# A change to a kernel

A Trainium2 kernel in raw Bass for eight cores. Each change is traced through the code before it is run; then its result is given, and at the end why.

## The inputs

The reference program's inputs, by name, type and shape, before any split over the cores:

~~~text
x: float32 [32, 64, 256]
ctx_2048: float32 [32, 64, 256]
L0_xattn_gamma: float32 [64]
L0_xattn_beta: float32 [64]
L0_xattn_Wq: float32 [512, 64]
L0_xattn_bq: float32 [512]
L0_xattn_Wkv: float32 [1024, 64]
L0_xattn_bkv: float32 [1024]
L0_xattn_Wo: float32 [64, 512]
L0_xattn_bo: float32 [64]
L1_xattn_ln1_w: float32 [256]
L1_xattn_ln1_b: float32 [256]
L1_xattn_ln2_w: float32 [256]
L1_xattn_ln2_b: float32 [256]
L1_xattn_maa_x: float32 [256]
L1_xattn_maa_w: float32 [256]
L1_xattn_maa_k: float32 [256]
L1_xattn_maa_v: float32 [256]
L1_xattn_maa_r: float32 [256]
L1_xattn_maa_g: float32 [256]
L1_xattn_maa_w1: float32 [256, 160]
L1_xattn_maa_w2: float32 [5, 32, 256]
L1_xattn_time_decay: float32 [256]
L1_xattn_decay_w1: float32 [256, 64]
L1_xattn_decay_w2: float32 [64, 256]
L1_xattn_faaaa: float32 [32, 8, 1]
L1_xattn_Wr: float32 [256, 256]
L1_xattn_Wk: float32 [256, 256]
L1_xattn_Wv: float32 [256, 256]
L1_xattn_Wg: float32 [256, 256]
L1_xattn_Wo: float32 [256, 256]
L1_xattn_gn_w: float32 [256]
L1_xattn_gn_b: float32 [256]
L1_xattn_fmaa_k: float32 [256]
L1_xattn_fmaa_r: float32 [256]
L1_xattn_fWk: float32 [256, 256]
L1_xattn_fWr: float32 [256, 256]
L1_xattn_fWv: float32 [256, 256]
~~~

## The kernel

This version passes the check below. Parts that the changes do not touch are left out, as marked.

~~~python
import numpy as np
import concourse.bass as bass
from concourse import mybir
from concourse.alu_op_type import AluOpType as ALU
from contextlib import ExitStack
from typing import Callable, NamedTuple
FP32 = mybir.dt.float32
FR = mybir.dt.float32r
BF16 = mybir.dt.bfloat16
ACT = mybir.ActivationFunctionType
CORES = 8
B_ALL, L, C = 32, 64, 256
B = B_ALL // CORES
P = 128
PAIRS = B // 2
CC = 64
HP = 4
H = 2 * HP
QT = C // P
UNITS = B * HP
T = B * L
TT = T // P
CT = C // P
HS = 8
MAA = 5
MD = 32
DD = 64
EPS = 1e-5
VECTORS = ["ln1_w", "ln1_b", "ln2_w", "ln2_b", "maa_x", "maa_w", "maa_k", "maa_v", "maa_r", "maa_g",
           "time_decay", "faaaa", "gn_w", "gn_b", "fmaa_k", "fmaa_r"]
SQUARES = ["Wr", "Wk", "Wv", "Wg", "Wo", "fWk", "fWr", "fWv"]
# ... lines 32 to 38 stand in the diff
    at, out = 0, {}
    for name, width in fields:
        out[name] = (at, width)
# ... lines 42 to 46 left out
def build(nc, dram):
    with ExitStack() as es:
        def sb(name, shape, dtype=FP32):
# ... lines 50 to 52 left out
        shared = Shared(nc, es, sb, sem)
        first = attention(nc, sb, sem, shared, dram)
        second = rwkv(nc, sb, sem, shared, dram)
# ... lines 56 to 82 left out
class Shared:
    def __init__(self, nc, es, sb, sem):
        self.psum = es.enter_context(nc.psum_tensor("psum", [P, 8 * 512], FP32))
        self.banks = [self.psum[:, b * 512:(b + 1) * 512] for b in range(8)]
        self.params = sb("params_sb", [P, WIDTH])
        self.X = sb("X", [P, PAIRS, C])
        self.ident = sb("ident", [P, P])
        self.eps = sb("eps", [P, 1])
# ... lines 91 to 93 left out
        self.norm1 = Norm(sb, sem, "time")
# ... lines 95 to 102 left out
        self.low_product = sem("low_product")
    def par(self, name, *dims):
        at, width = OFF[name]
        v = self.params[:, at:at + width]
        return v.rearrange("p (a b) -> p a b", a=dims[0]) if dims else v
    def keep_clock(self, nc, bank, n):
        for _ in range(n):
            nc.tensor.matmul(bank[:, :], self.idle[:, 0:P], self.idle[:, :], start=True, stop=True)
class Norm:
    def __init__(self, sb, sem, name):
# ... lines 113 to 116 left out
        self.xa = sb("xa_" + name, [P, CT, B, L + 1])
# ... lines 118 to 123 left out
        self.turned = sem("turned_" + name)
        self.affine_done = sem("affine_done_" + name)
        self.state_in = sem("state_in_" + name)
        self.diff_done = sem("diff_done_" + name)
    def moments(self, nc, dve, X, j):
        nc.vector.bn_stats(self.stat[:, j, :], X[:, j, :]).then_inc(self.stats_done, 1)
        dve.wait_ge(self.stats_done, j + 1)
        nc.vector.bn_aggr(self.mom[:, j, :], self.stat[:, j, :]).then_inc(self.moments_done, 1)
    def inverse_std(self, nc, act, eps, j):
        act.wait_ge(self.moments_done, j + 1)
        nc.scalar.activation(self.rstd[:, j:j + 1], self.mom[:, j, 1:2], ACT.Ln, bias=eps[:, 0:1])\
            .then_inc(self.log_done, 1)
        act.wait_ge(self.log_done, j + 1)
        nc.scalar.activation(self.rstd[:, j:j + 1], self.rstd[:, j:j + 1], ACT.Exp, scale=-0.5)\
            .then_inc(self.rstd_done, 1)
    def normalise(self, nc, dve, X, j):
        dve.wait_ge(self.rstd_done, j + 1)
        nc.vector.tensor_scalar(self.xh[:, j, :], X[:, j, :], self.mom[:, j, 0:1], self.rstd[:, j:j + 1],
                                ALU.subtract, ALU.mult).then_inc(self.normalised, 1)
    def turn(self, nc, pe, banks, ident, tokens):
        for j in tokens:
            pe.wait_ge(self.normalised, j + 1)
            for c in range(CT):
                ins = nc.tensor.transpose(banks[c][:, j * P:(j + 1) * P], self.xh[:, j, c * P:(c + 1) * P],
                                          ident[:, :])
                if j == tokens[-1]:
                    ins.then_inc(self.turned, 1)
    def tokens_before(self, c, tokens):
        return by_sample(self.sx[:, c, :])[:, tokens, :], self.xa[:, c, tokens, 0:L], self.xa[:, c, tokens, 1:L + 1]
    def affine(self, nc, act, banks, weight, bias, samples, done=0):
        for c in range(CT):
            act.wait_ge(self.turned, done + c + 1)
            nc.scalar.activation(self.xa[:, c, samples, 1:L + 1], by_sample(banks[c][:, 0:T])[:, samples, :],
# ... lines 157 to 163 stand in the diff
def by_sample(t):
    return t.rearrange("p (b l) -> p b l", l=L)
PAIR_SAMPLES = [slice(0, 2), slice(2, 4)]
def low_inputs(nc, dve, shared, pair):
    N1 = shared.norm1
    samples, done = PAIR_SAMPLES[pair], CT * pair
    for c in range(CT):
        N1.diff(nc, dve, c, samples, done)
    for c in range(CT):
        dve.wait_ge(N1.diff_done, done + c + 1)
        difference, _, token = N1.tokens_before(c, samples)
        nc.vector.scalar_tensor_tensor(by_sample(shared.xx[:, c, :])[:, samples, :], difference,
                                       shared.par("maa_x")[:, c:c + 1], token, ALU.mult, ALU.add)\
            .then_inc(shared.low_input, 1)
def low_products(nc, pe, shared, pair, low_banks):
    maa_w1 = shared.par("maa_w1", CT)
    for bank, cols in zip(low_banks, (slice(0, P), slice(P, P + MD))):
        for ci in range(CT):
            pe.wait_ge(shared.low_input, CT * pair + ci + 1)
            ins = nc.tensor.matmul(bank, maa_w1[:, ci, cols], shared.xx[:, ci, pair * P:(pair + 1) * P],
                                   start=ci == 0, stop=ci == CT - 1)
        ins.then_inc(shared.low_product, 1)
def attention(nc, sb, sem, shared, dram):
    banks, X, ident, norm1 = shared.banks, shared.X, shared.ident, shared.norm1
# ... lines 188 to 195 left out
    HALF = [slice(0, CC), slice(CC, P)]
# ... lines 197 to 219 left out
    turned = banks[4:6]
# ... lines 221 to 229 left out
    def both_scores(g):
        first = shared.psum[:, 4 * (g % 2) * C:4 * (g % 2 + 1) * C]
# ... lines 232 to 266 left out
    probs_ready = sem("probs_ready")
# ... lines 268 to 289 left out
        for half in range(2):
# ... lines 291 to 299 left out
    def gpsimd(pool):
        pool.wait_ge(loaded0[2], 16)
        nc.gpsimd.tensor_copy(ident[:, :], par0("ident")).then_inc(ident_copied, 1)
        def normalise(g, h):
            s = g % 2
            pool.wait_ge(recip_ready, 2 * g + h + 1)
            for q in range(QT):
                n = 2 * h + q
                row = probs[:, g % PROBS, h, q, :]
                nc.gpsimd.tensor_scalar(row, row, recip[:, s, n:n + 1], 1.0, ALU.mult, ALU.mult)\
                    .then_inc(norm_ready, 1)
        for g in range(UNITS):
# ... lines 312 to 327 left out
            if g > UNITS // 2 and g % 2:
                per_unit = HS // (UNITS // 4)
                first = (g - UNITS // 2) // 2 * per_unit
# ... lines 331 to 333 left out
    def vector(dve):
# ... lines 335 to 372 left out
        def invert_sums(g, h):
            s, cols = g % 2, slice(2 * h, 2 * h + 2)
            dve.wait_ge(probs_ready, 4 * g + 2 * h + 2)
            nc.vector.reciprocal(recip[:, s, cols], sums[:, s, cols]).then_inc(recip_ready, 1)
        def take(kind, n):
            bank = product_banks(kind, n)
# ... lines 379 to 383 left out
            elif kind == "ln":
                dve.wait_ge(norm1.turned, CT)
                nc.vector.tensor_scalar(norm1.xa[:, 1, PAIR_SAMPLES[0], 1:L + 1], by_sample(bank[1][:, 0:P]),
                                        shared.par("ln1_w")[:, 1:2], shared.par("ln1_b")[:, 1:2], ALU.mult, ALU.add)\
                    .then_inc(norm1.affine_done, 1)
            else:
                dve.wait_ge(z_full, n + 1)
                nc.vector.tensor_copy(z[:, n, 1, :, :], by_head(bank[1])).then_inc(z_by_dve, 1)
        def take_pT(g):
# ... lines 393 to 395 left out
            nc.vector.tensor_copy(row_half(g, 1), blocks(turned[1])).then_inc(pT_by_dve, 1)
        def add_residual(m, part):
            i, s = divmod(m, 2)
            rows = HALF[s]
            if part == 0:
                dve.wait_ge(attended, HP * (m + 1))
                nc.vector.scalar_tensor_tensor(X[rows, i, :], acc[s][0:CC], out_bias[rows, 0:1], X[rows, i, :],
                                               ALU.add, ALU.add).then_inc(first_added, 1)
            else:
                dve.wait_ge(first_added, m + 1)
                nc.vector.tensor_tensor(X[rows, i, :], acc[s][CC:P], X[rows, i, :], ALU.add)\
                    .then_inc(residual_added, 1)
# ... lines 408 to 413 left out
        nc.vector.tensor_tensor(out_bias[:, :], par0("bo"), bias_out, ALU.add).then_inc(out_bias_ready, 1)
# ... lines 415 to 421 left out
        for g in range(UNITS):
# ... lines 423 to 425 left out
            if g in IN_SLOT:
                take(*IN_SLOT[g])
# ... lines 428 to 449 stand in the diff
            act.dma_start(p0[:, cols], dram["params0_dram"][:, cols]).then_inc(loaded0[part], 16)
        act.preload_act_table_set("natural_log_exp_and_others")
        act.wait_ge(eps_set, 1)
        act.wait_ge(gn_vars, 1)
        nc.scalar.activation(rstd[:, :], block_var, ACT.Ln, bias=shared.eps[:, 0:1]).then_inc(gn_log, 1)
        act.wait_ge(gn_log, 1)
        nc.scalar.activation(rstd[:, :], rstd[:, :], ACT.Exp, scale=-0.5).then_inc(gn_rstd, 1)
        act.wait_ge(qk_folded, 1)
        nc.scalar.activation(wqk[:, :, 0, :], qk_fold[0], ACT.Copy, scale=SCALE).then_inc(wqk_by_act, 1)
        act.wait_ge(qq_bias_ready, 2)
        def exps(g, h):
# ... lines 461 to 464 left out
            for q in range(QT):
                n = 2 * h + q
                nc.scalar.activation(probs[:, g % PROBS, h, q, :], scores(g, h)[:, q * C:(q + 1) * C], ACT.Exp,
                                     bias=neg_max[:, s, n:n + 1], accum_out=sums[:, s, n:n + 1])\
                    .then_inc(probs_ready, 1)
        def take(kind, n):
            bank = product_banks(kind, n)
# ... lines 472 to 476 left out
            elif kind == "ln":
                act.wait_ge(norm1.turned, CT)
                nc.scalar.activation(norm1.xa[:, 0, PAIR_SAMPLES[0], 1:L + 1], by_sample(bank[0][:, 0:P]),
                                     ACT.Identity, scale=shared.par("ln1_w")[:, 0:1],
                                     bias=shared.par("ln1_b")[:, 0:1]).then_inc(norm1.affine_done, 1)
            else:
                act.wait_ge(z_full, n + 1)
                nc.scalar.copy(z[:, n, 0, :, :], by_head(bank[0])).then_inc(z_by_act, 1)
        def take_pT(g):
# ... lines 486 to 488 left out
            nc.scalar.copy(row_half(g, 0), blocks(turned[0])).then_inc(pT_by_act, 1)
# ... lines 490 to 500 left out
        for g in range(UNITS):
# ... lines 502 to 504 left out
            if 0 < g < UNITS - 1:
                exps(g + 1, 0)
            if g in IN_SLOT:
                take(*IN_SLOT[g])
            if 0 < g < UNITS - 1:
# ... lines 510 to 517 stand in the diff
        pe.wait_ge(loaded0[0], 16)
        pe.wait_ge(stats_done, 2 * PAIRS)
        nc.tensor.matmul(block_mean, block, moments[:, :, 0], start=True, stop=True).then_inc(gn_means, 1)
        shared.keep_clock(nc, turned[1], 2)
        pe.wait_ge(loaded0[1], 16)
        for v in range(HP):
            for h, copy in HALF_PAIRS:
                ins = nc.tensor.matmul(qk_fold[h][HALF[copy], v, :], wq[HALF[h], v, :], wk[HALF[h], v, :],
                                       start=True, stop=True)
        ins.then_inc(qk_folded, 1)
        pe.wait_ge(gn_offsets, 3)
        nc.tensor.matmul(block_var, block, spread[:, :], start=True, stop=True).then_inc(gn_vars, 1)
        for v in range(HP):
            for rows in HALF:
                ins = nc.tensor.matmul(bias_fold[rows, v, :], wk[:, v, :], bq[:, v, :], start=True, stop=True)
        ins.then_inc(bias_folded, 1)
        shared.keep_clock(nc, turned[1], 6)
        def wait_taken(kind, n):
            if kind == "ln":
                pe.wait_ge(norm1.affine_done, CT)
# ... lines 538 to 540 left out
        def product(kind, n):
            bank = product_banks(kind, n)
            if kind == "qq":
# ... lines 544 to 548 left out
                for s in range(2):
                    ins = nc.tensor.matmul(bank[s][:, 0:C], wqk[HALF[s], v, :, :], xn[HALF[s], p, :],
                                           start=True, stop=True)
                ins.then_inc(qq_full, 1)
            elif kind == "ln":
                norm1.turn(nc, pe, bank, ident, [0])
            else:
# ... lines 556 to 558 left out
                for k in range(QT):
                    ins = nc.tensor.matmul(bank[k][:, :], cd[HALF[k], n, k * P:(k + 1) * P], wz[HALF[k], :, :, :],
                                           start=True, stop=True)
                ins.then_inc(z_full, 1)
        def score(g):
# ... lines 564 to 574 left out
            for q in range(QT):
                for h in range(2):
                    ins = nc.tensor.matmul(scores(g, h)[:, q * C:(q + 1) * C],
# ... lines 578 to 580 left out
        def turn(g):
            if g == 0:
                pe.wait_ge(ident_copied, 1)
                wait_taken("z", 0)
            else:
                pe.wait_ge(pT_by_act, g)
                pe.wait_ge(pT_by_dve, g)
            if g in IN_SLOT:
                wait_taken(*IN_SLOT[g])
            for h in range(2):
                pe.wait_ge(norm_ready, 4 * g + 2 * h + 2)
                for k in range(QT):
                    for q in range(QT):
                        for r, rows in enumerate(HALF):
                            ins = nc.tensor.transpose(blocks(turned[r])[:, (h * QT + k) * QT + q, :],
                                                      probs[rows, g % PROBS, h, q, k * P:(k + 1) * P],
                                                      ident[rows, rows])
            ins.then_inc(turned_ready, 1)
        def attend(g):
            m, v = divmod(g, HP)
            if g == 0:
                pe.wait_ge(qq_by_dve, HP)
            if v == 0:
                pe.wait_ge(z_by_act, m + 1)
                pe.wait_ge(z_by_dve, m + 1)
                if m > 1:
                    pe.wait_ge(residual_added, m - 1)
            pe.wait_ge(pT_by_act, g + 1)
            pe.wait_ge(pT_by_dve, g + 1)
            for k in range(QT):
                for h in range(2):
                    ins = nc.tensor.matmul(acc[m % 2][HALF[h]], z[:, m, k, 2 * v + h, :], pT[:, g % 2, h, k, :],
                                           start=v == 0 and k == 0, stop=v == HP - 1 and k == QT - 1,
                                           skip_group_check=True)
            ins.then_inc(attended, 1)
# ... lines 616 to 626 left out
        for v in range(HP):
            for h, copy in HALF_PAIRS:
                ins = nc.tensor.matmul(z_fold[h][HALF[copy], v, :], wv[HALF[h], v, :], wo[HALF[h], v, :],
                                       start=True, stop=True)
        ins.then_inc(z_folded, 1)
        score(1)
        pe.wait_ge(probs_ready, 4)
# ... lines 634 to 640 left out
        for g in range(UNITS):
            m, v = divmod(g, HP)
            if g + 2 < UNITS:
                score(g + 2)
            if g in IN_SLOT:
# ... lines 646 to 671 stand in the diff
    low1 = sb("low1", [P, T])
    low2 = sb("low2", [MD, T])
    xj = [sb(f"xj{j}", [P, CT, T]) for j in range(MAA)]
    dh = sb("dh", [DD, T])
    we = sb("we", [P, CT, T])
    r, k, v1, g, uk, own, yd, sq, rstd = (
        sb(n, [P, CT, T]) for n in ("r", "k", "v1", "g", "uk", "own", "yd", "sq", "group_rstd"))
    vhi, vlo = (sb(n, [P, CT, T], FR) for n in ("vhi", "vlo"))
# ... lines 680 to 682 left out
    s = sb("s", [P, RING, T])
    rs = sb("rs", [P, RING, T])
    spread_copy = sb("spread_copy", [P, 2, T])
# ... lines 686 to 692 stand in the diff
             "rs_by_pool", "rs_by_dve", "rs_summed", "squared", "group_var", "group_log", "group_rstd",
             "scaled", "gated", "output_product", "residual_added", "affine_by_dve",
             "key_input", "receptance_input", "key_product",
             "key_relu", "key_squared", "receptance_product", "receptance_tanh", "value_product", "value_gated",
             "output_ready", "stored"]
# ... lines 698 to 710 stand in the diff
    v_banks = [bank[2], bank[3]]
    var_bank = [banks[5][:, 0:T], banks[5][:, T:2 * T]]
    output_bank = [bank[2], bank[3]]
    key_bank, receptance_bank = [bank[4], bank[5]], [bank[0], bank[1]]
# ... lines 715 to 721 stand in the diff
    KV_BY_POOL = (3, 6, 9, 12)
    SPREADS = [0, 1, 3, 2, 4, 6, 5, 7, 9, 8, 10, 12, 11, 13, 14, 15]
    def spread_bank(n):
        return v_banks[SPREADS.index(n) % VRING]
    def kv_before(n):
        return sum(1 for m in range(n + 1) if m not in KV_BY_POOL)
    def wait_spread_taken(engine, n):
        if n in KV_BY_POOL:
            engine.wait_ge(S["spread_copied"], KV_BY_POOL.index(n) + 1)
        else:
            engine.wait_ge(S["kv_by_dve"], kv_before(n))
    def count(step, group):
        return sum(1 for n in range(step + 1) if (n in RS_BY_DVE) == group)
# ... lines 735 to 744 stand in the diff
        for b in range(TT):
            sp.wait_ge(S["output_ready"], sum(1 for piece in VALUES if piece[0] <= b))
# ... lines 747 to 756 stand in the diff
            pool.wait_ge(S["spread_copied"], at + 1)
            pool.wait_ge(S["k_taken"], c + 1)
            nc.gpsimd.tensor_tensor(a[:, n, :, 1:L], by_sample(spread_copy[:, at % 2, :])[:, :, 0:L - 1],
                                    by_sample(k[:, c, :])[:, :, 0:L - 1], ALU.mult).then_inc(S["kv_by_pool"], 1)
        for n, (c, t) in enumerate(STEPS):
# ... lines 762 to 770 left out
            nc.gpsimd.tensor_tensor(rs[:, n % RING, :], r[:, c, :], s[:, n % RING, :], ALU.mult)\
                .then_inc(S["rs_by_pool"], 1)
    def vector(dve):
        def mixed(dst, N, weight, c, done, samples):
            nc.vector.scalar_tensor_tensor(by_sample(dst[:, c, :])[:, samples, :],
                                           by_sample(N.sx[:, c, :])[:, samples, :],
# ... lines 777 to 810 stand in the diff
                .then_inc(S["v_low"], 1)
        def ruk(c):
            dve.wait_ge(S["r_taken"], c + 1)
            nc.vector.scalar_tensor_tensor(uk[:, c, :], k[:, c, :], vec["faaaa"][:, c:c + 1], r[:, c, :],
                                           ALU.mult, ALU.mult).then_inc(S["ruk_ready"], 1)
        def own_part(c):
            dve.wait_ge(S["ruk_summed"], c + 1)
            dve.wait_ge(S["v_taken"], c + 1)
            nc.vector.tensor_tensor(own[:, c, :], ruk_bank[c], v1[:, c, :], ALU.mult).then_inc(S["own_ready"], 1)
# ... lines 820 to 823 left out
        def place_decay(c):
            dve.wait_ge(S["decay_ready"], c + 1)
            dve.wait_ge(S["v_taken"], 1)
            nc.vector.tensor_copy(decay_in_psum[c], wd[:, c, :, :]).then_inc(S["decay_placed"], 1)
# ... lines 828 to 834 left out
        def step(n):
# ... lines 836 to 838 left out
            if n in KV_BY_POOL:
                dve.wait_ge(S["kv_by_pool"], KV_BY_POOL.index(n) + 1)
            else:
                dve.wait_ge(S["v_spread"], SPREADS.index(n) + 1)
                nc.vector.tensor_tensor(a[:, n, :, 1:L], by_sample(spread_bank(n))[:, :, 0:L - 1],
                                        by_sample(k[:, c, :])[:, :, 0:L - 1], ALU.mult).then_inc(S["kv_by_dve"], 1)
# ... lines 845 to 852 left out
            nc.vector.tensor_tensor_scan(s[:, n % RING, :], factors.rearrange("p b l -> p (b l)"),
                                         a[:, n, :, :].rearrange("p b l -> p (b l)"), 0.0,
                                         ALU.mult, ALU.add).then_inc(S["state_ready"], 1)
        def group_norm(c, part):
            if part == 0:
                dve.wait_ge(S["group_rstd"], c + 1)
                nc.vector.scalar_tensor_tensor(yd[:, c, :], y[c], shared.gn_half[:, 0, c:c + 1],
                                               rstd[:, c, :], ALU.mult, ALU.mult).then_inc(S["scaled"], 1)
            if part == 1:
                dve.wait_ge(S["scaled"], c + 1)
                dve.wait_ge(S["gate_ready"], c + 1)
# ... lines 864 to 871 stand in the diff
            if n in RS_BY_DVE:
                products_with_r(n)
            for between in BETWEEN.get(n, ()):
# ... lines 875 to 877 left out
        for c in range(CT):
            for part in range(2):
                group_norm(c, part)
# ... lines 881 to 891 left out
        dve.wait_ge(N2.turned, 2)
# ... lines 893 to 895 left out
        def difference(b):
            dve.wait_ge(N2.affine_done, 1 if b == 0 else 1 + CT)
# ... lines 898 to 900 left out
            samples = PAIR_SAMPLES[b]
# ... lines 902 to 914 left out
        for b in range(TT):
            dve.wait_ge(S["key_relu"], b + 1)
            nc.vector.tensor_tensor(kk[:, b, :], kk[:, b, :], kk[:, b, :], ALU.mult).then_inc(S["key_squared"], 1)
        def gate_value(n):
# ... lines 919 to 921 left out
            nc.vector.scalar_tensor_tensor(rr[:, b, cols], rr[:, b, cols], 1.0, bank_cols, ALU.add, ALU.mult)\
                .then_inc(S["value_gated"], 1)
        def add_value(n):
            b, cols, _ = VALUES[n]
            dve.wait_ge(S["value_gated"], n + 1)
            nc.vector.scalar_tensor_tensor(X[:, b, cols], rr[:, b, cols], 0.5, X[:, b, cols], ALU.mult, ALU.add)\
                .then_inc(S["output_ready"], 1)
        gate_value(0)
        add_value(0)
        for part in (gate_value, add_value):
# ... lines 932 to 943 stand in the diff
            act.wait_ge(S[name + "_product"], c + 1)
            if name == "v":
                act.wait_ge(S["v_low"], c + 1)
            nc.scalar.copy(to[:, c, :], bank[c]).then_inc(S[name + "_taken"], 1)
        def take_high_v(c):
            act.wait_ge(S["v_product"], c + 1)
            nc.scalar.copy(vhi[:, c, :], v_bank[c]).then_inc(S["v_high"], 1)
        def decay(c):
            act.wait_ge(S["decay_product"], c + 1)
            nc.scalar.activation(we[:, c, :], decay_bank[c], ACT.Exp, bias=vec["time_decay"][:, c:c + 1])\
# ... lines 954 to 957 left out
        def copy_spread(n):
            at = KV_BY_POOL.index(n)
            act.wait_ge(S["v_spread"], SPREADS.index(n) + 1)
# ... lines 961 to 963 left out
        def gate_tanh(c):
            act.wait_ge(S["gate_product"], c + 1)
            nc.scalar.activation(g[:, c, :], gate_bank[c], ACT.Tanh, scale=0.5).then_inc(S["gate_tanh"], 1)
# ... lines 967 to 982 left out
        for c in range(CT):
# ... lines 984 to 991 left out
            nc.scalar.activation(rstd[:, c, :], rstd[:, c, :], ACT.Exp, scale=-0.5).then_inc(S["group_rstd"], 1)
        def affine(b, c):
            act.wait_ge(N2.turned, CT * b + c + 1)
            nc.scalar.activation(N2.xa[:, c, PAIR_SAMPLES[b], 1:L + 1],
                                 by_sample(turn2[b][c][:, b * P:(b + 1) * P]), ACT.Identity,
                                 scale=vec["ln2_w"][:, c:c + 1], bias=vec["ln2_b"][:, c:c + 1])\
                .then_inc(N2.affine_done, 1)
# ... lines 999 to 1007 left out
        for b in range(TT):
            act.wait_ge(S["receptance_product"], b + 1)
            nc.scalar.activation(rr[:, b, :], receptance_bank[b], ACT.Tanh, scale=0.5)\
                .then_inc(S["receptance_tanh"], 1)
    def tensor(pe):
        def product(bank, w, src, cols):
            for ci in range(CT):
                ins = nc.tensor.matmul(bank, w[:, ci, cols], src[:, ci, :], start=ci == 0, stop=ci == CT - 1)
# ... lines 1016 to 1038 stand in the diff
            if (name, c) == ("v", 1):
                pe.wait_ge(S["decay_rate"], 1)
            if (name, c) == ("r", 1):
                pe.wait_ge(S["k_taken"], 2)
            to = {"k": k_bank, "v": v_bank, "r": r_bank}[name][c]
            product(to, W["W" + name], xj[SRC[name]], tile(c)).then_inc(S[name + "_product"], 1)
        def project_decay(c):
            if c == 0:
                pe.wait_ge(S["decay_tanh"], 1)
            else:
                pe.wait_ge(S["r_taken"], 1)
            nc.tensor.matmul(decay_bank[c], decay_w2[0:DD, tile(c)], dh[:, :], start=True, stop=True)\
                .then_inc(S["decay_product"], 1)
        def sum_ruk(c):
            pe.wait_ge(S["ruk_ready"], c + 1)
            if c == 0:
                pe.wait_ge(S["v_taken"], 2)
            else:
                pe.wait_ge(S["own_ready"], 1)
# ... lines 1058 to 1064 stand in the diff
            product(gate_bank[c], W["Wg"], xj[SRC["g"]], tile(c)).then_inc(S["gate_product"], 1)
        def spread_v(at):
# ... lines 1067 to 1073 stand in the diff
            nc.tensor.matmul(spread_bank(n), shared.spread[:, t, :], vhi[:, c, :], start=True, stop=False)
            nc.tensor.matmul(spread_bank(n), shared.spread[:, t, :], vlo[:, c, :], start=False, stop=True)\
                .then_inc(S["v_spread"], 1)
        def sum_rs(n):
# ... lines 1078 to 1084 stand in the diff
            pe.wait_ge(S["own_ready"], c + 1)
            nc.tensor.matmul(y[c], centre8, own[:, c, :], start=False, stop=False)
        def variance(c):
            pe.wait_ge(S["squared"], c + 1)
            if c == 0:
                pe.wait_ge(S["own_ready"], 2)
# ... lines 1091 to 1116 stand in the diff
        for n in range(NS):
            if n + VRING < NS:
                spread_v(n + VRING)
            for between in BETWEEN.get(n, ()):
# ... lines 1121 to 1128 left out
        def token_product(bank, src, w, done, ready):
            for ci in range(CT):
                pe.wait_ge(ready, ci + 1)
                for b in range(TT):
                    ins = nc.tensor.matmul(bank[b], src[:, ci, b * P:(b + 1) * P], w[:, ci, :],
                                           start=ci == 0, stop=ci == CT - 1)
                    if ci == CT - 1:
                        ins.then_inc(done, 1)
# ... lines 1137 to 1142 left out
        def key(b):
            for c in range(CT):
                for ci in range(CT):
                    if c == 0:
                        pe.wait_ge(S["key_input"], CT * b + ci + 1)
                    ins = nc.tensor.matmul(key_bank[b][:, tile(c)], W["fWk"][:, ci, tile(c)],
                                           fk[:, ci, b * P:(b + 1) * P], start=ci == 0, stop=ci == CT - 1)
            ins.then_inc(S["key_product"], 1)
        def receptance(b):
            pe.wait_ge(S["receptance_input"], CT * (b + 1))
            for ci in range(CT):
                ins = nc.tensor.matmul(receptance_bank[b], fr[:, ci, b * P:(b + 1) * P], W["fWr"][:, ci, :],
                                       start=ci == 0, stop=ci == CT - 1)
            ins.then_inc(S["receptance_product"], 1)
        def value(b, cols, bank_cols):
            pe.wait_ge(S["key_squared"], b + 1)
            for ci in range(CT):
                ins = nc.tensor.matmul(bank_cols, kk[:, b, tile(ci)], W["fWv"][:, ci, cols],
                                       start=ci == 0, stop=ci == CT - 1)
            ins.then_inc(S["value_product"], 1)
# ... lines 1163 to 1182 left out
def tiles(a):
    return a.reshape(-1, P, a.shape[1]).transpose(1, 0, 2).reshape(P, -1)
def pack0(inputs):
# ... lines 1186 to 1189 left out
    def by_head(w):
        pairs = w.reshape(HP, 2, CC, -1)
        full = np.zeros((HP, 2, CC, 2, w.shape[1]), w.dtype)
        for h in range(2):
            full[:, h, :, h] = pairs[:, h]
        return tiles(full.reshape(HP * P, -1))
    f = {"wq": tiles(l0("Wq")), "wk": tiles(l0("Wkv")[:HP * P]), "wv": tiles(l0("Wkv")[HP * P:]),
         "bq": by_head(l0("bq")[:, None]), "wo": tiles(np.ascontiguousarray(l0("Wo").T)),
         "bv": l0("bkv")[HP * P:].reshape(HP, P).T,
         "gamma": twice(l0("gamma")[:, None]), "beta": twice(l0("beta")[:, None]), "bo": twice(l0("bo")[:, None]),
         **constants0()}
    return np.ascontiguousarray(np.concatenate([f[name] for name, _ in FIELDS0], 1))
def pack(inputs):
    def l1(name):
        return np.asarray(inputs["L1_xattn_" + name])
    def padded(a):
# ... lines 1206 to 1217 stand in the diff
    for name in SQUARES:
        f[name] = tiles(l1(name).T)
    return np.ascontiguousarray(np.concatenate([f[name] for name, _ in FIELDS], 1))
def kernel(**inputs):
    import concourse.bacc as bacc
    from concourse.bass_utils import run_bass_kernel_spmd
    x = np.asarray(inputs["x"])
    context = np.asarray(inputs["ctx_2048"])
# ... lines 1226 to 1235 left out
    dram = {n: nc.dram_tensor(n, v.shape, FP32, kind="ExternalInput").ap() for n, v in in_maps[0].items()}
    dram["out_dram"] = nc.dram_tensor("out_dram", (PAIRS, P, C), FP32, kind="ExternalOutput").ap()
# ... lines 1238 to 1240 left out
~~~

## The check

Each version is built for the chip and then run in the instruction-level simulator with its race detector on. The run must end, and the outputs must be finite and agree with the reference within bounds. A version can fail by a data race, a semaphore race, a deadlock, NaN or inf, wrong values, a read of memory that it has not written, or a refusal by the build. The simulator fills memory that was never written with NaN and refuses most reads of bytes that still belong to an earlier tile. The race detector takes semaphore waits and drains, with what follows from them, as order. Queue order serves between TensorE's matmuls and transposes, except in the row-tile case below; on another engine it does not order a compute instruction's write after an earlier compute instruction's read, whatever the distance. It also counts as data races, when nothing orders them, two engines on one PSUM bank and 32-partition quadrant, reads included; two matmuls from different row tiles of one tiling mode into one bank and quadrant; and two Pool instructions in which different Q7 cores both read or both write the same 16 partitions, the cores being counted from each operand's start partition. A wait on an engine's compute instruction covers its earlier compute instructions. Most reads of SBUF or PSUM bytes last written under another tensor's name are refused, padding included.

## Change 1, to the kernel above

~~~diff
--- before.py
+++ after.py
@@ -32,7 +32,7 @@
 FIELDS0 = [("block", P), ("gamma", 1), ("beta", 1), ("wq", HP * CC), ("wk", HP * CC), ("bq", 2 * HP),
            ("wv", HP * CC), ("wo", HP * CC), ("bv", HP), ("bo", 1), ("ident", P)]
 FIELDS = [*[(n, CT) for n in VECTORS],
-          ("maa_w1", CT * MAA * MD), ("maa_w2", 4 * C), ("maa_w2g", C), ("decay_w1", CT * DD), ("decay_w2", C),
+          ("maa_w1", CT * MAA * MD), ("maa_w2", C), ("maa_w2g", C), ("decay_w1", CT * DD), ("decay_w2", C),
           *[(n, CT * C) for n in SQUARES],
           ("ones8", P), ("mean8", P), ("centre8", P), ("spread", HS * P), ("gather", HS * P)]
 def offsets(fields):
@@ -157,7 +157,7 @@
                                  ACT.Identity, scale=weight[:, c:c + 1], bias=bias[:, c:c + 1])\
                 .then_inc(self.affine_done, 1)
     def diff(self, nc, dve, c, samples, done=0):
-        dve.wait_ge(self.affine_done, done + (c + 1 if done else CT))
+        dve.wait_ge(self.affine_done, done + CT)
         dve.wait_ge(self.state_in, 1)
         difference, before, token = self.tokens_before(c, samples)
         nc.vector.tensor_tensor(difference, before, token, ALU.subtract).then_inc(self.diff_done, 1)
@@ -428,22 +428,25 @@
             if g + 2 < UNITS:
                 row_max(g + 2)
             if g + 1 < UNITS:
+                if g == UNITS - 2:
+                    low_inputs(nc, dve, shared, 0)
                 for h in range(2) if g > 0 else (1,):
                     invert_sums(g + 1, h)
-            if m > 0 and v in (1, 2):
+            if 0 < m < B - 1 and v in (1, 2):
                 add_residual(m - 1, v - 1)
+            if g == UNITS - 1:
+                for part in range(2):
+                    add_residual(B - 2, part)
             if m == B - 2 and v == 3:
                 dve.wait_ge(residual_added, 2)
                 norm1.moments(nc, dve, X, 0)
             if m == B - 1 and v == 0:
                 norm1.normalise(nc, dve, X, 0)
         take_pT(UNITS - 1)
-        low_inputs(nc, dve, shared, 0)
         for part in range(2):
             add_residual(B - 1, part)
         dve.wait_ge(residual_added, B)
         norm1.moments(nc, dve, X, 1)
-        norm1.normalise(nc, dve, X, 1)
     def scalar(act):
         for part in range(2):
             cols = slice(*PARTS0[part:part + 2])
@@ -510,8 +513,8 @@
                 exps(g + 1, 1)
             if m == B - 2 and v == 3:
                 norm1.inverse_std(nc, act, shared.eps, 0)
+        act.preload_act_table(ACT.Tanh)
         take_pT(UNITS - 1)
-        norm1.inverse_std(nc, act, shared.eps, 1)
     def tensor(pe):
         pe.wait_ge(idle_set, 1)
         shared.keep_clock(nc, turned[1], 10)
@@ -646,26 +649,29 @@
                 pe.wait_ge(pT_by_act, g)
                 pe.wait_ge(pT_by_dve, g)
                 product(*IN_SLOT[g])
-            if g > 0:
+            if g == UNITS - 1:
+                pe.wait_ge(probs_ready, 4 * UNITS)
+                low_products(nc, pe, shared, 0, low_banks_of(shared, 0))
+                turn(g)
                 attend(g - 1)
-            turn(g)
+            else:
+                if g > 0:
+                    attend(g - 1)
+                turn(g)
             if g == 0:
                 pe.wait_ge(probs_ready, 8)
                 shared.keep_clock(nc, banks[2], 3)
         attend(UNITS - 1)
-        low_products(nc, pe, shared, 0, low_banks_of(shared, 0))
-        shared.keep_clock(nc, banks[0], 7)
     return Layer(sync, gpsimd, vector, scalar, tensor)
 def low_banks_of(shared, pair):
-    if pair == 0:
-        return shared.banks[6][:, 0:P], shared.banks[6][0:MD, P:2 * P]
-    return shared.banks[4][:, 0:P], shared.banks[5][0:MD, 0:P]
+    bank = shared.banks[2 if pair == 0 else 7]
+    return bank[:, 0:P], bank[0:MD, P:2 * P]
 def rwkv(nc, sb, sem, shared, dram):
     par, banks, X, ident = shared.par, shared.banks, shared.X, shared.ident
     N1, N2, wd, a = shared.norm1, shared.norm2, shared.wd, shared.a
     ones8, mean8, centre8 = par("ones8"), par("mean8"), par("centre8")
     gather = par("gather", HS)
-    maa_w1, maa_w2, maa_w2g = par("maa_w1", CT), par("maa_w2", 4), par("maa_w2g")
+    maa_w1, maa_w2, maa_w2g = par("maa_w1", CT), par("maa_w2"), par("maa_w2g")
     decay_w1, decay_w2 = par("decay_w1", CT), par("decay_w2")
     W = {n: par(n, CT) for n in SQUARES}
     vec = {n: par(n) for n in VECTORS}
@@ -686,7 +692,8 @@
     fk, fr = (sb(n, [P, CT, T]) for n in ("fk", "fr"))
     kk = sb("kk", [P, TT, CT * P])
     rr = sb("rr", [P, TT, C])
-    names = ["low_tanh", "mix_product", "mix_difference", "mixed_by_dve", "mixed_by_pool",
+    names = ["low_tanh", "mix_product", "g_mix_product", "mix_difference", "w_mixed", "k_mixed", "v_mixed",
+             "r_mixed", "g_mixed",
              "decay_low", "decay_tanh", "decay_product", "decay_rate", "decay_ready", "k_product", "k_taken",
              "v_product", "v_taken", "v_high", "v_low", "r_product", "r_taken", "ruk_ready", "ruk_summed",
              "own_ready", "gate_product", "gate_tanh", "gate_ready", "v_spread", "kv_by_dve", "kv_by_pool", "spread_copied", "decay_placed", "state_ready",
@@ -698,13 +705,11 @@
     S = {n: sem("l1_" + n) for n in names}
     decay_low = banks[6][0:DD, 0:T]
     bank = [bank[:, 0:T] for bank in banks]
-    turn1 = y = [bank[0], bank[1]]
+    y = [bank[0], bank[1]]
+    turn1 = [bank[4], bank[5]]
     turn2 = [[bank[0], bank[1]], [bank[7], bank[6]]]
-    mix_banks = [[bank[2], bank[3]], [bank[0], bank[1]], [bank[2], bank[3]], [bank[0], bank[1]], [bank[0], bank[1]]]
-    MIX_BEFORE = {2: 0, 3: 1, 4: 3}
-    HALVES = [slice(0, P), slice(P, T)]
-    def mix_count(i, c=CT - 1, half=1):
-        return CT * i + c + 1 + (2 * CT if half else 0)
+    g_mix_bank = [bank[0], bank[1]]
+    PAIR_TOKENS = [slice(0, P), slice(P, T)]
     k_bank, v_bank, decay_bank, r_bank = [bank[7], bank[7]], [bank[4], bank[5]], [bank[5], bank[6]], [bank[6], bank[7]]
     ruk_bank, gate_bank = [bank[5], bank[5]], [bank[6], bank[7]]
     decay_in_psum = [by_sample(banks[4][:, c * T:(c + 1) * T]) for c in range(CT)]
@@ -715,7 +720,16 @@
     VALUES = [(0, slice(0, C), bank[2]), (1, slice(0, P), bank[3][:, 0:P]), (1, slice(P, C), bank[4][:, 0:P])]
     MIX = ("w", "k", "v", "r", "g")
     SRC = {"w": 0, "k": 1, "v": 2, "r": 3, "g": 4}
-    MIXED_BY_POOL = ("k", "r")
+    BY_PAIR = ("w", "v", "k")
+    DIFFERENCES = [*[(name, c, pair) for pair in range(PAIRS) for name in BY_PAIR for c in range(CT)],
+                   *[(name, c, None) for name in ("r", "g") for c in range(CT)]]
+    def mix_bank(name, c, pair):
+        if name == "g":
+            return g_mix_bank[c]
+        tokens = slice(0, T) if pair is None else PAIR_TOKENS[pair]
+        return banks[SRC[name]][:, c * T:(c + 1) * T][:, tokens]
+    def difference_count(name, pair, c=CT - 1):
+        return DIFFERENCES.index((name, c, pair)) + 1
     STEPS = [(c, t) for c in range(CT) for t in range(HS)]
     NS = len(STEPS)
     RS_BY_DVE = (NS - 1,)
@@ -735,10 +749,6 @@
     def wait_rs(engine, n):
         by_dve = n in RS_BY_DVE
         engine.wait_ge(S["rs_by_dve" if by_dve else "rs_by_pool"], count(n, by_dve))
-    def wait_mixed(engine, name):
-        by_pool = name in MIXED_BY_POOL
-        own = [m for m in MIX if (m in MIXED_BY_POOL) == by_pool]
-        engine.wait_ge(S["mixed_by_pool" if by_pool else "mixed_by_dve"], own.index(name) + 1)
     def tiles_by_sample(t):
         return t.rearrange("p c (b l) -> p c b l", b=B)
     def sync(sp):
@@ -747,10 +757,9 @@
             sp.dma_start(dram["out_dram"][b], X[:, b, :]).then_inc(S["stored"], 16)
         sp.wait_ge(S["stored"], 16 * TT)
     def gpsimd(pool):
-        for name in MIXED_BY_POOL:
-            pool.wait_ge(S["mix_difference"], mix_count(MIX.index(name)))
-            x = tiles_by_sample(xj[SRC[name]][:, :, :])
-            nc.gpsimd.tensor_tensor(x, x, N1.xa[:, :, :, 1:L + 1], ALU.add).then_inc(S["mixed_by_pool"], 1)
+        pool.wait_ge(S["mix_difference"], difference_count("r", None))
+        x = tiles_by_sample(xj[SRC["r"]][:, :, :])
+        nc.gpsimd.tensor_tensor(x, x, N1.xa[:, :, :, 1:L + 1], ALU.add).then_inc(S["r_mixed"], 1)
         def products_with_k(n):
             c = STEPS[n][0]
             at = KV_BY_POOL.index(n)
@@ -777,34 +786,39 @@
                                            vec[weight][:, c:c + 1], N.xa[:, c, samples, 1:L + 1],
                                            ALU.mult, ALU.add).then_inc(done, 1)
         dve.wait_ge(shared.constants_ready, 3 + HS)
-        for c in range(CT):
-            dve.wait_ge(N1.turned, CT + c + 1)
-            nc.vector.tensor_scalar(N1.xa[:, c, PAIR_SAMPLES[1], 1:L + 1], by_sample(turn1[c][:, P:T]),
-                                    vec["ln1_w"][:, c:c + 1], vec["ln1_b"][:, c:c + 1], ALU.mult, ALU.add)\
-                .then_inc(N1.affine_done, 1)
-        low_inputs(nc, dve, shared, 1)
-        def add_token(name):
-            dve.wait_ge(S["mix_difference"], mix_count(MIX.index(name)))
-            x = tiles_by_sample(xj[SRC[name]][:, :, :])
-            nc.vector.tensor_tensor(x, x, N1.xa[:, :, :, 1:L + 1], ALU.add).then_inc(S["mixed_by_dve"], 1)
-        def mix_difference(i, c, half=None):
-            name = MIX[i]
-            tokens = slice(0, T) if half is None else HALVES[half]
-            dve.wait_ge(S["mix_product"], mix_count(i, c, 0 if half == 0 else 1))
-            nc.vector.scalar_tensor_tensor(xj[SRC[name]][:, c, tokens], mix_banks[i][c][:, tokens],
+        def add_token(name, pair):
+            dve.wait_ge(S["mix_difference"], difference_count(name, pair))
+            tokens, samples = (slice(0, T), slice(0, B)) if pair is None else (PAIR_TOKENS[pair], PAIR_SAMPLES[pair])
+            x = xj[SRC[name]][:, :, tokens].rearrange("p c (b l) -> p c b l", l=L)
+            nc.vector.tensor_tensor(x, x, N1.xa[:, :, samples, 1:L + 1], ALU.add).then_inc(S[name + "_mixed"], 1)
+        def mix_difference(name, c, pair):
+            tokens = slice(0, T) if pair is None else PAIR_TOKENS[pair]
+            if name == "g":
+                dve.wait_ge(S["g_mix_product"], c + 1)
+            else:
+                dve.wait_ge(S["mix_product"], PAIRS * CT if pair is None else CT * pair + c + 1)
+            nc.vector.scalar_tensor_tensor(xj[SRC[name]][:, c, tokens], mix_bank(name, c, pair),
                                            vec["maa_" + name][:, c:c + 1], N1.sx[:, c, tokens],
                                            ALU.add, ALU.mult).then_inc(S["mix_difference"], 1)
-        def mix_in(i, half=None):
+        for c in range(CT):
+            mix_difference("w", c, 0)
+        N1.normalise(nc, dve, X, 1)
+        add_token("w", 0)
+        mix_difference("v", 0, 0)
+        dve.wait_ge(N1.turned, CT + 1)
+        nc.vector.tensor_scalar(N1.xa[:, 0, PAIR_SAMPLES[1], 1:L + 1], by_sample(turn1[0][:, P:T]),
+                                vec["ln1_w"][:, 0:1], vec["ln1_b"][:, 0:1], ALU.mult, ALU.add)\
+            .then_inc(N1.affine_done, 1)
+        low_inputs(nc, dve, shared, 1)
+        mix_difference("v", 1, 0)
+        add_token("v", 0)
+        for c in range(CT):
+            mix_difference("k", c, 0)
+        add_token("k", 0)
+        for name in BY_PAIR:
             for c in range(CT):
-                mix_difference(i, c, half)
-            if MIX[i] not in MIXED_BY_POOL and half != 0:
-                add_token(MIX[i])
-        for i in range(2):
-            mix_in(i, 0)
-        for i in range(2):
-            mix_in(i, 1)
-        for i in range(2, MAA - 1):
-            mix_in(i)
+                mix_difference(name, c, 1)
+            add_token(name, 1)
         def v_low(c):
             dve.wait_ge(S["v_high"], c + 1)
             nc.vector.tensor_tensor(vlo[:, c, :], v_bank[c], vhi[:, c, :].bitcast(FP32), ALU.subtract)\
@@ -864,8 +878,10 @@
                 nc.vector.scalar_tensor_tensor(yd[:, c, :], yd[:, c, :], shared.gn_half[:, 1, c:c + 1],
                                                g[:, c, :], ALU.add, ALU.mult).then_inc(S["gated"], 1)
         v_low(0)
-        BETWEEN = {0: [lambda: place_decay(0)], 1: [lambda: mix_difference(MAA - 1, 0)], 2: [lambda: mix_difference(MAA - 1, 1)],
-                   3: [lambda: ruk(0)], 4: [lambda: v_low(1)], 5: [lambda: add_token("g")],
+        for c in range(CT):
+            mix_difference("r", c, None)
+        BETWEEN = {0: [lambda: place_decay(0)], 1: [lambda: mix_difference("g", 0, None)], 2: [lambda: mix_difference("g", 1, None)],
+                   3: [lambda: ruk(0)], 4: [lambda: v_low(1)], 5: [lambda: add_token("g", None)],
                    6: [lambda: place_decay(1)], 7: [lambda: ruk(1)], 8: [lambda: own_part(0)], 13: [lambda: own_part(1)]}
         for n in range(NS):
             step(n)
@@ -932,12 +948,19 @@
             for n in range(1, len(VALUES)):
                 part(n)
     def scalar(act):
+        def low_tanh(pair):
+            for n, (low, bank) in enumerate(zip((low1, low2), low_banks_of(shared, pair))):
+                act.wait_ge(shared.low_product, 2 * pair + n + 1)
+                nc.scalar.activation(low[:, pair * P:(pair + 1) * P], bank, ACT.Tanh).then_inc(S["low_tanh"], 1)
+        low_tanh(0)
+        act.preload_act_table_set("natural_log_exp_and_others")
+        N1.inverse_std(nc, act, shared.eps, 1)
+        act.wait_ge(N1.turned, 2 * CT)
+        nc.scalar.activation(N1.xa[:, 1, PAIR_SAMPLES[1], 1:L + 1], by_sample(turn1[1][:, P:T]), ACT.Identity,
+                             scale=vec["ln1_w"][:, 1:2], bias=vec["ln1_b"][:, 1:2]).then_inc(N1.affine_done, 1)
         act.preload_act_table(ACT.Tanh)
-        for pair in range(PAIRS):
-            for n, (low, bank) in enumerate(zip((low1, low2), low_banks_of(shared, pair))):
-                act.wait_ge(shared.low_product, 2 if pair == 0 else 2 + n + 1)
-                nc.scalar.activation(low[:, pair * P:(pair + 1) * P], bank, ACT.Tanh).then_inc(S["low_tanh"], 1)
-        act.wait_ge(S["decay_low"], 1)
+        low_tanh(1)
+        act.wait_ge(S["decay_low"], PAIRS)
         nc.scalar.activation(dh[:, :], decay_low, ACT.Tanh).then_inc(S["decay_tanh"], 1)
         def take(name, c):
             to, bank = {"k": (k, k_bank), "r": (r, r_bank), "v": (v1, v_bank)}[name]
@@ -1016,23 +1039,46 @@
             return ins
         def tile(c):
             return slice(c * P, (c + 1) * P)
-        N1.turn(nc, pe, turn1, ident, [1])
-        def mix(i, half=None):
-            j = SRC[MIX[i]]
-            tokens = slice(0, T) if half is None else HALVES[half]
-            w, src = (maa_w2g[0:MD], low2) if j == 4 else (maa_w2[:, j], low1)
-            pe.wait_ge(S["low_tanh"], 1 if half == 0 else 4 if j == 4 else 3)
+        def mix(pair):
+            pe.wait_ge(S["low_tanh"], 2 if pair == 0 else 3)
+            if pair > 0:
+                pe.wait_ge(S["mix_difference"], difference_count("k", pair - 1))
             for c in range(CT):
-                if half == 1:
-                    pe.wait_ge(S["mix_difference"], mix_count(i, c, 0))
-                if i in MIX_BEFORE:
-                    pe.wait_ge(S["mix_difference"], mix_count(MIX_BEFORE[i], c))
-                nc.tensor.matmul(mix_banks[i][c][:, tokens], w[:, tile(c)], src[:, tokens],
-                                 start=True, stop=True).then_inc(S["mix_product"], 1)
+                for name in MIX[:4]:
+                    j = SRC[name]
+                    rows = slice(j * MD, (j + 1) * MD)
+                    ins = nc.tensor.matmul(mix_bank(name, c, pair), maa_w2[rows, tile(c)],
+                                           low1[rows, PAIR_TOKENS[pair]], start=True, stop=True)
+                ins.then_inc(S["mix_product"], 1)
+        def mix_g():
+            pe.wait_ge(S["low_tanh"], 2 * PAIRS)
+            pe.wait_ge(S["mix_difference"], difference_count("k", 1))
+            for c in range(CT):
+                nc.tensor.matmul(g_mix_bank[c], maa_w2g[0:MD, tile(c)], low2[:, :], start=True, stop=True)\
+                    .then_inc(S["g_mix_product"], 1)
+        def project_low_decay(pair):
+            pe.wait_ge(S["w_mixed"], pair + 1)
+            tokens = PAIR_TOKENS[pair]
+            for ci in range(CT):
+                ins = nc.tensor.matmul(decay_low[:, tokens], decay_w1[:, ci, :], xj[SRC["w"]][:, ci, tokens],
+                                       start=ci == 0, stop=ci == CT - 1)
+            ins.then_inc(S["decay_low"], 1)
+        def project_v(pair):
+            pe.wait_ge(S["v_mixed"], pair + 1)
+            if pair == 0:
+                pe.wait_ge(N1.affine_done, 2 * CT)
+            tokens = PAIR_TOKENS[pair]
+            for ci in range(CT):
+                ins = nc.tensor.matmul(v_bank[0][:, tokens], W["Wv"][:, ci, tile(0)], xj[SRC["v"]][:, ci, tokens],
+                                       start=ci == 0, stop=ci == CT - 1)
+            if pair == 1:
+                ins.then_inc(S["v_product"], 1)
         def project(name, c):
-            if c == 0:
-                wait_mixed(pe, name)
-            if name in ("k", "v") and c == 0:
+            if (name, c) == ("k", 0):
+                pe.wait_ge(S["k_mixed"], PAIRS)
+            if (name, c) == ("r", 0):
+                pe.wait_ge(S["r_mixed"], 1)
+            if (name, c) == ("k", 0):
                 pe.wait_ge(S["low_tanh"], 2 * PAIRS)
             if (name, c) == ("k", 1):
                 pe.wait_ge(S["k_taken"], 1)
@@ -1058,7 +1104,7 @@
             nc.tensor.matmul(ruk_bank[c], ones8, uk[:, c, :], start=True, stop=True).then_inc(S["ruk_summed"], 1)
         def project_gate(c):
             if c == 0:
-                wait_mixed(pe, "g")
+                pe.wait_ge(S["g_mixed"], 1)
                 pe.wait_ge(S["decay_rate"], 2)
             else:
                 pe.wait_ge(S["r_taken"], 2)
@@ -1067,7 +1113,7 @@
             n = SPREADS[at]
             c, t = STEPS[n]
             if at == 0:
-                pe.wait_ge(S["mix_difference"], mix_count(2))
+                pe.wait_ge(S["mix_difference"], difference_count("r", None))
             if at >= VRING:
                 wait_spread_taken(pe, SPREADS[at - VRING])
             pe.wait_ge(S["v_low"], c + 1)
@@ -1078,7 +1124,7 @@
             c, t = STEPS[n]
             wait_rs(pe, n)
             if n == 0:
-                pe.wait_ge(S["mix_difference"], mix_count(MAA - 1))
+                pe.wait_ge(S["mix_difference"], difference_count("g", None))
             nc.tensor.matmul(y[c], gather[:, t, :], rs[:, n % RING, :], start=t == 0, stop=t == HS - 1)\
                 .then_inc(S["rs_summed"], 1)
         def add_own(c):
@@ -1091,26 +1137,21 @@
             else:
                 pe.wait_ge(S["group_log"], 1)
             nc.tensor.matmul(var_bank[c], mean8, sq[:, c, :], start=True, stop=True).then_inc(S["group_var"], 1)
-        mix(0, 0)
+        mix(0)
+        shared.keep_clock(nc, banks[5], 9)
+        N1.turn(nc, pe, turn1, ident, [1])
+        project_low_decay(0)
         low_products(nc, pe, shared, 1, low_banks_of(shared, 1))
-        pe.wait_ge(N1.affine_done, 2 * CT)
-        mix(1, 0)
-        mix(0, 1)
-        mix(1, 1)
-        mix(2)
-        wait_mixed(pe, "w")
-        for ci in range(CT):
-            ins = nc.tensor.matmul(decay_low, decay_w1[:, ci, :], xj[SRC["w"]][:, ci, :],
-                                   start=ci == 0, stop=ci == CT - 1)
-        ins.then_inc(S["decay_low"], 1)
-        mix(3)
-        project("v", 0)
+        project_v(0)
+        mix(1)
+        project_low_decay(1)
+        project_v(1)
+        project_decay(0)
         project("k", 0)
-        project_decay(0)
         for n in range(VRING):
             spread_v(n)
         project("r", 0)
-        mix(4)
+        mix_g()
         BETWEEN = {0: [lambda: project("k", 1)], 2: [lambda: project("v", 1)], 3: [lambda: project_decay(1)],
                    4: [lambda: project("r", 1)], 6: [lambda: sum_ruk(0)],
                    7: [lambda: project_gate(0)], 10: [lambda: sum_ruk(1), lambda: add_own(0)], 11: [lambda: project_gate(1)]}
@@ -1206,12 +1247,7 @@
         full = np.zeros((P, a.shape[1]), a.dtype)
         full[:a.shape[0]] = a
         return full
-    def rows_alone(a):
-        full = np.zeros((len(a), MD, len(a), C), a.dtype)
-        for j, rows in enumerate(a):
-            full[j, :, j] = rows
-        return full.reshape(P, -1)
-    f = {"maa_w1": tiles(l1("maa_w1")), "maa_w2": rows_alone(l1("maa_w2")[:4]), "maa_w2g": padded(l1("maa_w2")[4]),
+    f = {"maa_w1": tiles(l1("maa_w1")), "maa_w2": l1("maa_w2")[:4].reshape(P, C), "maa_w2g": padded(l1("maa_w2")[4]),
          "decay_w1": tiles(l1("decay_w1")), "decay_w2": padded(l1("decay_w2")), **constants()}
     for name in VECTORS:
         f[name] = l1(name).reshape(CT, P).T
~~~

### Trace

1. The diff in order:
- `FIELDS`: `maa_w2` shrinks from 4*C to C columns, so `params` gets smaller.
- `Norm.diff`: waits `affine_done` at done+CT.
- Attention vector: `low_inputs(…, 0)` moves to g == 14, `add_residual(2)` to g == 15, and `normalise(1)` leaves.
- Attention scalar: Tanh preload added, `inverse_std(1)` leaves.
- Attention tensor: at g == 15, `low_products` pair 0, then `turn(15)` before `attend(14)`; trailing clock matmuls leave.
- `low_banks_of`: both low tiles of a pair in one bank, 2 or 7.
- rwkv set-up: new semaphores; `turn1` on banks 4 and 5; `mix_bank` puts both c of a name in bank SRC[name]; `g_mix_bank` on banks 0 and 1.
- Pool: adds the token for "r" only.
- rwkv vector: differences per pair, affine of c = 0, `low_inputs` pair 1.
- rwkv scalar: `low_tanh(pair)`, `inverse_std(1)`, affine of c = 1.
- rwkv tensor: `mix(pair)`, `mix_g`, `project_low_decay`, `project_v`, new order.
- `pack`: `maa_w2` reshaped to (P, C).

2. Packing. `l1("maa_w2")[:4].reshape(P, C)` places the weights of mix j on rows 32j..32j+31. `rows = slice(j * MD, (j + 1) * MD)` takes those rows, and `low1[rows, …]` holds the matching low columns. The contraction over 32 rows equals the former one over 128 rows with zeros. The TensorE page of the Trainium skill gives tile starts at 0/32/64/96, so row 96 is legal there. Closed.

3. Row tiles in one bank. Name j writes only bank j, so within `mix` no bank sees two row tiles. `mix_g` uses row tile 0 into banks 0 and 1, and bank 1 held k from row tile 1. `mix_g` waits `difference_count("k", 1)`. The list is w0 w1 v0 v1 k0 k1 for pair 0, then six more for pair 1, which gives 12. That DVE increment follows DVE's own wait for the second mix's matmuls. Closed by that wait.

4. Does `low_products` at g == 15 deadlock? It needs `low_input` 1 and 2, which DVE gives at g == 14 after `affine_done` ≥ 2. Those counts come from the "ln" slot. `IN_SLOT` is left out, so whether its slot is at most 14 cannot be seen. The `probs_ready` wait is 4*16 = 64, reached by ACT's `exps(15, 1)` issued at g == 14. `turn(15)` needs pT counts of 15, and `take_pT(14)` is not printed. No cycle shows in the printed lines.

5. Bank 2 for pair 0. Unit 15 is odd, so `both_scores` gives psum columns 1024..2047, banks 2 and 3. The wait at 64 covers every exp read of them. ACT reads the low tiles only after its `take_pT(UNITS - 1)`, which takes what `turn(15)` wrote, and `turn(15)` is issued after both low groups. Its wait line is left out, but a wait on that turn's increment covers the low matmuls. `low_tanh(0)` then seems ordered.

6. Residuals. `add_residual(0)` and `(1)` run at m = 1, 2. Part 0 of `add_residual(2)` waits `attended` ≥ 12. `attend(12)` needs `residual_added` ≥ 1*(3-1) = 2, which is met at g = 10. Moments 0 at g = 11 wait for 2. The counts agree.

7. `mix(0)` against its first reader. PE waits `low_tanh` ≥ 2 and runs c = 0: w into bank 0 cols 0..127, k into bank 1, v into bank 2, r into bank 3. The `ins.then_inc(S["mix_product"], 1)` is inside the c loop, so the count becomes 1 here. PE goes on with c = 1: w into `banks[0][:, 256:512]`, cols 256..383 of the same bank 0, all 128 partitions.
DVE begins `mix_difference("w", 0, 0)`: `dve.wait_ge(S["mix_product"], … CT * pair + c + 1)` with pair 0, c 0 is a wait for 1. It then reads `mix_bank("w", 0, 0)`, bank 0 cols 0..127.

8. Is there another order between these two? PE has no wait between c = 0 and c = 1 when pair is 0, since `if pair > 0` guards the only other one, before the loop. DVE's earlier waits concern `constants_ready` and the attention layer, all unrelated to the c = 1 matmul. The increment that would cover it is the second `mix_product`, which DVE waits for only at w, c = 1. So a TensorE write and a VectorE read meet on bank 0 in every quadrant with nothing ordering them. The PSUM page of the Trainium skill says a different address in the same bank and quadrant still collides. The replaced code kept c = 0 and c = 1 in different banks (`[bank[0], bank[1]]`), so its per-c counts were enough. This is a data race.

9. Pair 1 of `mix`: DVE waits CT + c + 1 = 3 for w, c = 0 while PE may write w, c = 1 into bank 0. Whether other DVE waits hide it matters less: between them stand `turned` 3 and `low_inputs`, all before `mix(1)` in PE's order. The same race is open.

10. `low_tanh(1)`: `low_products` increments `low_product` once per bank argument, to 3 after the group in bank 7 cols 0..127. PE then writes bank 7 partitions 0..31 cols 128..255, with its `low_input` waits already met. ACT waits `2 * pair + n + 1` = 3 and reads all 128 partitions of cols 0..127. Quadrant 0 of bank 7 is shared with no order. The former pair 0 code, with both tiles in bank 6, waited 2 for both. This is a second conflict of the same kind.

11. Banks 4 and 5. Clock matmuls fill bank 5 after `attend(15)`, which waited for pT counts of 16. `N1.turn` writes banks 4 and 5 and increments `turned` on c = 0 and c = 1. DVE waits 3 and reads bank 4, while the later transpose is in bank 5; ACT waits 4 and reads bank 5. `project_v(0)` waits `affine_done` ≥ 4 before writing bank 4. Closed.

12. `project_low_decay(0)` writes bank 6 after `w_mixed` ≥ 1, which DVE gives after its own residual reads. The decay count is PAIRS = 2, matching the ACT wait. The "r" differences read bank 3 after `mix_product` ≥ 4, which covers both mixes. Closed.

13. Weighing: the numbers and the packing agree, and no cycle is visible. The first fault met is bank 0 in step 7: the count of 1 releases DVE while PE's next w matmul goes to the same bank. It depends on no left-out line. Steps 9 and 10 repeat it on banks 0 and 7. The forecast is a reported data race through a PSUM bank conflict.

Verdict before the run: it fails with a data race (chance of passing: 4 in 100).

### Result

The version failed with a data race.

~~~text
PsumBankConflict: PSUM bank conflict (core 0): DVE READ(psum) and the earlier PE WRITE(psum) both use PSUM bank 0, partitions 0-31, and nothing orders them: the earlier instruction is PE instruction #493 and engine DVE is only synchronized with PE instructions through #492.
Prior Instruction I-1727 :  PE Matmult out=[dt.float32@psum_set+256:[[4096, 128], [1, 128]]] in=[dt.float32@low1_set:[[256, 32], [1, 128]], dt.float32@params_sb_set+480:[[7776, 32], [1, 128]]] start_tensor_calc=True stop_tensor_calc=True tile_size=(32, 128) tile_position=(0, 0) 
Current Instruction I-482 : DVE TensorScalarPtr wait:S[l1_mix_product]>=1 out=[dt.float32@xj0_set:[[512, 128], [1, 128]]] in=[dt.float32@psum_set:[[4096, 128], [1, 128]], dt.float32@params_sb_set+10:[[7776, 128], [1, 1]], dt.float32@sx_time_set:[[512, 128], [1, 128]]] op0=AluOpType.add reverse0=False op1=AluOpType.mult reverse1=False apply_transpose=False is_tensor_scalar_addr=False is_scalar_tensor_tensor=True is_tensor_tensor_scan=False negate_second_output=False  update:S[l1_mix_difference]++1
~~~

## Trying a fix

Steps 7 and 8 found it. I-482 waits `mix_product` >= 1, while I-1727, PE #493, is the c = 1 write at psum offset 256 in bank 0; DVE knows PE only through #492. Steps 9 and 10 name the same slip for pair 1 and bank 7.

~~~diff
--- before.py
+++ after.py
@@ -797,5 +797,5 @@
                 dve.wait_ge(S["g_mix_product"], c + 1)
             else:
-                dve.wait_ge(S["mix_product"], PAIRS * CT if pair is None else CT * pair + c + 1)
+                dve.wait_ge(S["mix_product"], PAIRS * CT if pair is None else CT * (pair + 1))
             nc.vector.scalar_tensor_tensor(xj[SRC[name]][:, c, tokens], mix_bank(name, c, pair),
                                            vec["maa_" + name][:, c:c + 1], N1.sx[:, c, tokens],
@@ -951,5 +951,5 @@
         def low_tanh(pair):
             for n, (low, bank) in enumerate(zip((low1, low2), low_banks_of(shared, pair))):
-                act.wait_ge(shared.low_product, 2 * pair + n + 1)
+                act.wait_ge(shared.low_product, 2 * (pair + 1))
                 nc.scalar.activation(low[:, pair * P:(pair + 1) * P], bank, ACT.Tanh).then_inc(S["low_tanh"], 1)
         low_tanh(0)
~~~

DVE now waits for 2 or 4 `mix_product` increments, so both c writes of a pair precede its reads; ACT waits for 2 or 4 `low_product` increments, covering both groups in bank 2 or 7. PE needs no reader between the two writes of either pair, so no cycle arises, and the counts match. The bank layout stays. The left-out waits and a later conflict hidden by this first one are the remaining risk. Chance of passing: 85 in 100.

The patched version passed the check.

The run confirms that the patched version passes; it was not run on a chip. The patch cures the fault: one count now covers both c writes of a pair. It gives up the overlap of the c = 0 difference of `w` with PE's c = 1 matmuls, and, for pair 1, of ACT's `low1` read with the `low2` group. The bank layout stays. The ACT hunk closes step 10's conflict by the code, but no run tested it alone.

## Why change 1 failed

The check and the Trainium skill's PSUM page decide it: two engines on one bank and 32-partition quadrant need order, whatever the columns. Before the change, the two c outputs had separate banks, and pair 1's low tiles lay in banks 4 and 5.

A chip could be harmed too, if the accesses overlap: that page reports, measured on trn2, `PSUM_COLLISION`, status 1004 and wrong data in colliding reads.

The trace in hindsight. The forecast was right. Step 8, building on step 7, decided it.

The first result settles steps 7 and 8. It leaves open step 9 (pair 1, count 3) and step 10 (bank 7, count 3), because the run stopped at the first conflict. The code supports both. The patched version has neither: it waits for 4 `mix_product` increments before pair 1's reads, and for 4 `low_product` increments before ACT reads bank 7. Its pass agrees with this, but does not show that either would have been reported.

Steps 4 and 5 rested partly on left-out lines (`IN_SLOT`, the wait in `take_pT`), and step 12 on the unprinted banks of `acc`.

To carry over. When a change packs outputs that had separate PSUM banks into one bank, check that the count which releases a reader on another engine also covers every matmul into that bank and its quadrants that is not itself ordered after the read, not only the one that wrote the columns read.
